# The VectorE-computed key-tile exponentials in attention: Horner scratch buffer, issue slots and split of their weighted sums

A Trainium2 kernel in raw Bass, reviewed for correctness before it was run.

## The reference

~~~python
import numpy as np
import jax
import jax.numpy as jnp
def _softmax(x, axis=-1):
    return jax.nn.softmax(x, axis=axis)
def _gelu(x):
    return jax.nn.gelu(x, approximate=True)
def _silu(x):
    return jax.nn.silu(x)
def _sigmoid(x):
    return jax.nn.sigmoid(x)
def _layernorm(x, axis=-1, eps=1e-05):
    m = jnp.mean(x, axis=axis, keepdims=True)
    v = jnp.var(x, axis=axis, keepdims=True)
    return (x - m) / jnp.sqrt(v + eps)
def _scatter_add(tgt, idx, src, axis=0):
    return tgt.at[idx].add(src)
def _segment_sum(src, seg, n):
    return jax.ops.segment_sum(src, seg, n)
kernel_name = 'mk_prb_d1_jaxref_r4_e2324d'
def setup_inputs(seed: int=0):
    np.random.seed(seed)
    _w = jnp.asarray
    def _L0_attn_setup():
        import jax, jax.numpy as jnp
        import numpy as np
        import math
        N_HEADS = 16
        DIM = 256
        B, S = (2, 512)
        def _split_heads(x, n_heads):
            b, s, d = x.shape
            dh = d // n_heads
            return x.reshape(b, s, n_heads, dh).transpose(0, 2, 1, 3)
        key = jax.random.key(seed)
        ks = jax.random.split(key, 9)
        std = 0.02
        inp = {'query': jax.random.normal(ks[0], (B, S, DIM), dtype=jnp.float32), 'mask': jnp.ones((B, S), dtype=jnp.int64), 'q_w': jax.random.normal(ks[1], (DIM, DIM), dtype=jnp.float32) * std, 'q_b': jnp.zeros((DIM,), dtype=jnp.float32), 'k_w': jax.random.normal(ks[2], (DIM, DIM), dtype=jnp.float32) * std, 'k_b': jnp.zeros((DIM,), dtype=jnp.float32), 'v_w': jax.random.normal(ks[3], (DIM, DIM), dtype=jnp.float32) * std, 'v_b': jnp.zeros((DIM,), dtype=jnp.float32), 'out_w': jax.random.normal(ks[4], (DIM, DIM), dtype=jnp.float32) * std, 'out_b': jnp.zeros((DIM,), dtype=jnp.float32)}
        return inp
    _L0_attn_in = _L0_attn_setup()
    def _L0_ffn_setup():
        import jax, jax.numpy as jnp
        import numpy as np
        FP8_MAX = 448.0
        def quant_fp8(x):
            amax = jnp.max(jnp.abs(x)).astype(jnp.float32)
            scale = jnp.minimum(FP8_MAX / jnp.maximum(amax, 1e-12), FP8_MAX)
            x_fp8 = jnp.clip(x * scale, -FP8_MAX, FP8_MAX).astype(jnp.float8_e4m3fn)
            return (x_fp8, 1.0 / scale)
        key = jax.random.key(seed)
        k1, k2, k3 = jax.random.split(key, 3)
        B, S, IN, OUT = (4, 2048, 256, 256)
        input = jax.random.normal(k1, (B, S, IN), dtype=jnp.float32)
        bound = 1.0 / np.sqrt(IN)
        weight = jax.random.uniform(k2, (OUT, IN), dtype=jnp.float32, minval=-bound, maxval=bound)
        bias = jax.random.uniform(k3, (OUT,), dtype=jnp.float32, minval=-bound, maxval=bound)
        return {'input': input, 'weight': weight, 'bias': bias}
    _L0_ffn_in = _L0_ffn_setup()
    _d = {'L0_attn_query': _L0_attn_in['query'], 'L0_attn_mask': _L0_attn_in['mask'], 'L0_attn_q_w': _L0_attn_in['q_w'], 'L0_attn_q_b': _L0_attn_in['q_b'], 'L0_attn_k_w': _L0_attn_in['k_w'], 'L0_attn_k_b': _L0_attn_in['k_b'], 'L0_attn_v_w': _L0_attn_in['v_w'], 'L0_attn_v_b': _L0_attn_in['v_b'], 'L0_attn_out_w': _L0_attn_in['out_w'], 'L0_attn_out_b': _L0_attn_in['out_b'], 'L0_ffn_weight': _L0_ffn_in['weight'], 'L0_ffn_bias': _L0_ffn_in['bias']}
    _x0 = _d['L0_attn_query']
    _d['L0_attn_query'] = jax.random.normal(jax.random.fold_in(jax.random.key(seed), 1), (1, 4096, 256), dtype=_x0.dtype)
    del _x0
    return _d
def reference(L0_attn_query, L0_attn_mask, L0_attn_q_w, L0_attn_q_b, L0_attn_k_w, L0_attn_k_b, L0_attn_v_w, L0_attn_v_b, L0_attn_out_w, L0_attn_out_b, L0_ffn_weight, L0_ffn_bias):
    def _L0_attn_ref(query, mask, q_w, q_b, k_w, k_b, v_w, v_b, out_w, out_b):
        import jax, jax.numpy as jnp
        import numpy as np
        import math
        N_HEADS = 16
        DIM = 256
        B, S = (2, 512)
        def _split_heads(x, n_heads):
            b, s, d = x.shape
            dh = d // n_heads
            return x.reshape(b, s, n_heads, dh).transpose(0, 2, 1, 3)
        b, s, d = query.shape
        h = N_HEADS
        dh = d // h
        scale = math.sqrt(dh)
        q = _split_heads(query @ q_w.T + q_b, h) / scale
        k = _split_heads(query @ k_w.T + k_b, h)
        v = _split_heads(query @ v_w.T + v_b, h)
        scores = jnp.einsum('bhqd,bhkd->bhqk', q, k)
        attn = jax.nn.softmax(scores.astype(jnp.float32), axis=-1).astype(query.dtype)
        ctx = jnp.einsum('bhqk,bhkd->bhqd', attn, v)
        ctx = ctx.transpose(0, 2, 1, 3).reshape(b, s, d)
        out = ctx @ out_w.T + out_b
        return out
    def _L0_ffn_ref(input, weight, bias):
        import jax, jax.numpy as jnp
        import numpy as np
        FP8_MAX = 448.0
        def quant_fp8(x):
            amax = jnp.max(jnp.abs(x)).astype(jnp.float32)
            scale = jnp.minimum(FP8_MAX / jnp.maximum(amax, 1e-12), FP8_MAX)
            x_fp8 = jnp.clip(x * scale, -FP8_MAX, FP8_MAX).astype(jnp.float8_e4m3fn)
            return (x_fp8, 1.0 / scale)
        prev_shape = input.shape
        x2d = input.reshape(-1, weight.shape[1])
        w_fp8, w_scale = quant_fp8(weight)
        x_fp8, x_scale = quant_fp8(x2d)
        acc = jnp.matmul(x_fp8.astype(jnp.float32), w_fp8.astype(jnp.float32).T)
        out2d = (acc * (x_scale * w_scale) + bias).astype(jnp.bfloat16)
        out = out2d.reshape(*prev_shape[:-1], weight.shape[0]).astype(input.dtype)
        return out
    x = L0_attn_query
    xn = _layernorm(x, axis=-1)
    x = x + _L0_attn_ref(xn, L0_attn_mask, L0_attn_q_w, L0_attn_q_b, L0_attn_k_w, L0_attn_k_b, L0_attn_v_w, L0_attn_v_b, L0_attn_out_w, L0_attn_out_b) + _L0_ffn_ref(xn, L0_ffn_weight, L0_ffn_bias)
    return x
_drawn_inputs = setup_inputs
def setup_inputs(seed=0):
    import zlib
    import numpy as np
    out = dict(_drawn_inputs(seed))
    spreads = {'L0_attn_q_b': (0.0, 0.8),
     'L0_attn_k_b': (0.0, 0.8),
     'L0_attn_v_b': (0.0, 0.316),
     'L0_attn_out_b': (0.0, 0.1)}
    factors = {'L0_attn_q_w': 8.0, 'L0_attn_k_w': 8.0, 'L0_attn_v_w': 8.0}
    for name, (base, spread) in spreads.items():
        noise = np.random.default_rng([zlib.crc32(name.encode()), seed]).standard_normal(out[name].shape)
        drawn = base * np.exp(spread * noise) if base else spread * noise
        out[name] = jnp.asarray(drawn.astype(out[name].dtype))
    for name, factor in factors.items():
        out[name] = (out[name] * factor).astype(out[name].dtype)
    return out
~~~

## The kernel before

This version passed the check below.

Parts that the change does not touch are left out, as marked.

~~~python
from contextlib import ExitStack
import concourse.bass as bass
from concourse import mybir
ALU = mybir.AluOpType
ACT = mybir.ActivationFunctionType
AX = mybir.AxisListType
F32 = mybir.dt.float32
BF16 = mybir.dt.bfloat16
F32R = mybir.dt.float32r
I32 = mybir.dt.int32
P = 128
HEADS = 16
EPS = 1e-5
FP8_MAX = 448.0
FP8_MIN_NORMAL = 2.0 ** -6
ROUND_TO_3_BITS = 1.5 * 2.0 ** 20
EXPONENT_BITS = 0x7F800000
PARTS = 2
Q_TERMS = (0, 0, 1)
K_TERMS = (0, 1, 0)
TERMS = len(Q_TERMS)
GROUPS = 2
GROUP = 64
OVERFLOW_MARGIN = 2.0 ** 10
HEADROOM = 16.0
LOG2E = 1.4426950408889634
ONE_BITS = 0x3F800000
MANTISSA_BITS = 0x007FFFFF
EXP_BIAS = 1013270912.0
POLY = (-0.1511656492948532, 12.309608459472656, 23.089841842651367, 37.712982177734375)
LEAD = 3
WIDE = 2
BUFS = 3
RING = 16
VCOLS = 32
def program(nc, x, wq, bq, wk, bk, wv, bv, wo, bo, wf, bf, out):
    _, S, D = x.shape
    DH = D // HEADS
    KD = D // P
    NT = S // P
    CHUNK = 512
    CT = CHUNK // P
    NCH = S // CHUNK
    QB = 4
    UQ = QB * CHUNK
    UNITS = S // UQ
    KT = S // P
    STEPS = UNITS * KT
    UT = UQ // P
    KROWS = TERMS * DH
    STACK = KROWS + PARTS
    UG = UQ // GROUPS
    GT = UG // P
    LOADS = 16 * GROUPS * TERMS
    ROW_LOADS = 16 * GROUPS * PARTS
    D_ROWS = (KT // 2 - 1, KT - 1)
    A_ROWS = [kt for kt in range(KT) if kt not in D_ROWS]
    D_SLOTS = ((2, 4, 6, 14), (16, 24, 30, 36))
    D_SUM = ((23, 27), (51, 53))
    HALF = 2 * CHUNK
    MAX_SLOTS, MAX_TURN = (38, 40), 48
    UT4 = QB * len(A_ROWS)
    UE = UT4 // WIDE
    HT, HE = UNITS * UT4, UNITS * UE
    AK = CHUNK // UT
    SCALE = float(DH) ** -0.5
    UNIT = LOG2E * 2.0 ** 23
    NH1 = HEADS + 1
    assert (KD, UNITS, DH, KROWS, RING % WIDE, HT % RING, HE % BUFS, UT4 % WIDE) == (2, 2, 16, 48, 0, 0, 0, 0)
    q_dram = nc.dram_tensor("q_parts", [PARTS, NH1 * DH, S], F32, kind="Internal").ap()
    k_dram = nc.dram_tensor("k_parts", [PARTS, NH1 * DH, S], F32, kind="Internal").ap()
    xnT_dram = nc.dram_tensor("xnT_copy", [P, KD, S], F32, kind="Internal").ap()
    with ExitStack() as ctx:
        def sb(name, shape, dt=F32):
            return ctx.enter_context(nc.sbuf_tensor(name, shape, dt))
        def sem(name):
            return ctx.enter_context(nc.semaphore(name))
        x_all = sb("x_all", [P, NT, D])
        xn_all = sb("xn_all", [P, NT, D])
        ctx_all = xn_all
# ... lines 81 to 98 left out
        out_scale = sb("out_scale", [P, 1])
        powers = sb("powers", [P, HALF])
        bits = sb("bits", [P, HALF])
        PART_WORDS = PARTS * CHUNK
        parts = {2 + i: t.rearrange("p (a c) -> p a c", a=PARTS) for i, t in enumerate((powers, bits))}
        q_st = sb("q_st", [P, S // GROUPS])
        k_st = sb("k_st", [P, S])
        q_mm, k_mm = q_st.bitcast(F32R), k_st.bitcast(F32R)
        q_top, k_top = (t.bitcast(BF16).rearrange("p (c two) -> p c two", two=2)[:, :, 1] for t in (q_st, k_st))
        v_st = sb("v_st", [P, KT, VCOLS])
        probs = sb("probs", [P, RING * CHUNK])
        xnc = [probs[:, i * CT * D:(i + 1) * CT * D].rearrange("p (t d) -> p t d", t=CT) for i in range(2)]
        xnTc = [probs[:, (2 + i) * CT * D:(3 + i) * CT * D].rearrange("p (k c) -> p k c", k=KD) for i in range(2)]
        xnT_again = [probs[:, i * CT * D:(i + 1) * CT * D].rearrange("p (k c) -> p k c", k=KD) for i in range(4)]
        for at, i in enumerate((4, 5, 0, 1)):
            words = probs[:, 4 * CT * D + at * PART_WORDS:4 * CT * D + (at + 1) * PART_WORDS]
            parts[i] = words.rearrange("p (a c) -> p a c", a=PARTS)
        mcol = sb("mcol", [P, UT])
        mpart = sb("mpart", [P, S // CHUNK])
        neg = sb("neg", [P, P // UT, UT])
        neg_full = sb("neg_full", [P, UT])
        neg_row = sb("neg_row", [PARTS * UT, P])
        o_sb = sb("o_sb", [P, CHUNK])
        o_junk = sb("o_junk", [P, CHUNK])
        o_inf = sb("o_inf", [P, UNITS * HEADS])
        rden = sb("rden", [P, UT])
        all_ok = sb("all_ok", [P, 2])
        flag = sb("flag", [1, 1], I32)
        xq = w_sb["f"][:, :, :].rearrange("p k n -> p (k n)")
        qt = [sb("qt0", [P, CHUNK]), sb("qt1", [P, CHUNK]), o_junk]
        x8T = sb("x8T", [P, KD, S], BF16)
        w8T = sb("w8T", [P, KD, D], BF16)
        ctxT = xnTc[0]
        y_sb = [parts[2 + i][:, 0, :].bitcast(BF16)[:, 0:CHUNK] for i in range(2)]
        res = [o_sb, o_junk]
        o_out = [qt[0], qt[1]]
        banks = ctx.enter_context(nc.psum_tensor("banks", [P, 8, CHUNK], F32))
        acc = banks[:, 6, :]
        misc = banks[:, 7, :]
        x_in = [sem("x_in_first"), sem("x_in_rest")]
        q_scaled = sem("q_scaled")
        w_in = {n: sem(f"w_in_{n}") for n in "qkvof"}
        bias_in = sem("bias_in")
        consts = sem("consts")
        ln_chain = sem("ln_chain")
        var_ready = sem("var_ready")
        root_ready = sem("root_ready")
        xn_first = sem("xn_first")
        xn_ready = sem("xn_ready")
        amax_ready = sem("amax_ready")
        amax_shared = sem("amax_shared")
# ... lines 150 to 175 left out
        GROUPS_OUT = NT // CT
        OUT_ORDER = [g for u in range(UNITS) for g in range(GROUPS_OUT) if g % UNITS == u]
        FLAG_AT = 5
        class Pass:
            def __init__(self, tag, full):
# ... lines 181 to 186 left out
                self.exp_done = sem(f"{tag}_exp_done")
                self.pv_done = sem(f"{tag}_pv_done")
                self.acc_free = sem(f"{tag}_acc_free")
                self.misc_full = sem(f"{tag}_misc_full")
# ... lines 191 to 195 left out
                self.d_chain = sem(f"{tag}_d_chain")
                self.d_ready = sem(f"{tag}_d_ready")
                self.max_links = 2 + full * UT
                self.sum_links = 2 if full else 3
                self.head_links = UNITS * (self.max_links + self.sum_links)
                self.sums_written = [HEADS * self.head_links + self.max_links
                                     - (UNITS - 1 - u) * (self.max_links + self.sum_links) for u in range(UNITS)]
                self.max_jobs = UT * (S // CHUNK) if full else 1
                self.unit_jobs = QB * len(D_ROWS) + self.max_jobs + 1
                self.head_jobs = UNITS * self.unit_jobs
        first = Pass("a", False)
        second = Pass("b", True)
        LO_0, SAVED_0, V_0 = 4, 16, 4
        EXP_0 = 2 * HE
        PV_0 = STEPS
        ACC_0 = 1
        OUT_0 = 16
        FIRST_MAX = (3, 4)
        TURN_FIRST = 5
        def bank_of(o, par):
            return banks[:, 2 + 2 * par + o, :]
        def buffer_of(o, par, n=None):
            return 2 * (par if n is None else n % 3) + o
        def saved_in_half_1(i, uses):
            return SAVED_0 + (32 * (NCH // 2) if i < 4 else 0) + 16 * uses
        def exp_of(tile):
            return tile // WIDE
        SUM_ORDER = []
        for e in range(UE):
            SUM_ORDER += [(e, i, None, None, kt) for i, kt in enumerate(A_ROWS) if exp_of(QB * i + QB - 1) == e]
            SUM_ORDER += [(e, None, d, half, D_ROWS[d]) for d in range(len(D_ROWS)) for half in range(2)
                          if D_SUM[d][half] == e]
        WHOLE = [(i, d) for _, i, d, half, _ in SUM_ORDER if half != 0]
        SUM_OF_A = {i: pos for pos, (i, _) in enumerate(WHOLE) if i is not None}
        SUM_OF_D = {d: pos for pos, (_, d) in enumerate(WHOLE) if d is not None}
        def ring_user(tile):
            before, t = divmod(tile - RING, HT)
            u, r = divmod(t, UT4)
            return before * STEPS + u * KT + SUM_OF_A[r // QB]
        tok = "(t p) d -> p t d"
        x_v = x.rearrange("b s d -> (b s) d").rearrange(tok, p=P)
        out_v = out.rearrange("b s d -> (b s) d").rearrange(tok, p=P)
        block = ctx.enter_context(nc.Block())
        @block.sync
        def _(sp):
            wn = {"q": wq, "k": wk, "v": wv, "o": wo, "f": wf}
            def load_w(n):
                sp.dma_start(w_sb[n][:, :, :], wn[n].rearrange("(k p) n -> p k n", p=P)).then_inc(w_in[n], 16)
            def load_x(t0, t1, s):
                sp.dma_start(x_all[:, t0:t1, :], x_v[:, t0:t1, :]).then_inc(s, 16)
            for t in range(0, 8, 2):
                load_x(t, t + 2, x_in[0])
            load_w("q")
            load_w("k")
# ... lines 250 to 270 left out
            for c in (first, second):
                sp.sem_inc(c.exp_done, EXP_0)
                sp.sem_inc(c.pv_done, PV_0)
                sp.sem_inc(c.acc_free, ACC_0)
            def save_parts(n, cc, par, half):
                cols = bass.ds(cc * CHUNK + par * UQ, CHUNK)
                for o in range(2):
                    if o or half:
                        sp.wait_ge(lo_done, n * 2 + (LO_0 + o + 1 + half * 2 * NCH))
                    i = buffer_of(o, par, n if half else None)
                    buf, saved = parts[i], parts_saved[i]
                    dram = (q_dram, k_dram)[o][:, :, cols].rearrange("a r c -> r a c")
                    sp.dma_start(dram[half * P:(half + 1) * P], buf[:, :, :]).then_inc(saved, 16)
                    if half == 0:
# ... lines 285 to 318 left out
            def load_k(c, head, half):
                rows, cols = bass.ds(head * DH, DH), slice(half * (S // 2), (half + 1) * (S // 2))
                for i_term, i in enumerate(K_TERMS):
                    for g in range(GROUPS):
                        at = g * GROUP + i_term * DH
                        sp.dma_start(k_st[at:at + DH, cols], k_dram[i, rows, cols]).then_inc(c.k_in[half], 16)
            def load_rows(c, u, count):
                sp.wait_ge(c.row_ready, count)
# ... lines 327 to 350 left out
            for i in range(6):
                sp.wait_ge(parts_saved[i], saved_in_half_1(i, len(range(i // 2, NCH, 3))))
            def attend(c):
                if c.full:
                    load_first_head(c)
                    load_rows(c, 0, 1)
                with sp.Fori(0, HEADS) as h:
                    nxt = sp.snap(h + 1)
                    if not c.full:
                        sp.wait_ge(xq_used, h + 1)
                        half_cols = xnT_dram.rearrange("p k s -> p (k s)")
# ... lines 362 to 366 left out
                    load_k(c, nxt, 0)
                    if not c.full:
                        load_rows(c, 0, h * 2 + 3)
                    sp.wait_ge(c.st_done, h * HE + HE)
# ... lines 371 to 378 left out
            def outputs(again):
                ok = None
                for i, g in enumerate(OUT_ORDER):
                    n = again * GROUPS_OUT + i
                    if not again and i == FLAG_AT + 1:
                        sp.wait_ge(flag_ready, 1)
                        ok = sp.value_load(flag[0:1, 0:1], min_val=0, max_val=P)
# ... lines 386 to 403 left out
        def _(pool):
# ... lines 405 to 429 left out
            RMAX = bass.bass_isa.ReduceOp.max
# ... lines 431 to 433 left out
            def attend(c):
                with pool.Fori(0, HEADS) as h:
                    for half in range(2):
                        pool.wait_ge(c.pv_done, h * STEPS + (PV_0 - STEPS) + KT + (half + 1) * (KT // 2))
                        rows = slice(half * (KT // 2), (half + 1) * (KT // 2))
                        src = v_all.rearrange("p (c u i) d -> p u c i d", u=UNITS, i=CT)[:, half]
                        pool.tensor_copy(v_st[:, rows, 0:DH].rearrange("p (c i) d -> p c i d", i=CT),
                                         src[:, :, :, bass.ds(h * DH, DH)]).then_inc(c.v_in[half], 1)
# ... lines 442 to 448 left out
        def _(act):
# ... lines 450 to 471 left out
            def group(cc, last):
                if not last:
                    root(cc + 1)
                for par in range(2):
                    n = cc * 2 + par
                    high(n, cc, par, 0, 0)
                    high(n, cc, par, 1, 0)
                    if not (last and par):
                        copy_turned(n + 1, 1 - par, cc * 16 + (SAVED_0 + 16 * par))
            with act.Fori(0, NCH // 2 - 1) as cc:
# ... lines 482 to 485 left out
            for n in range(NCH):
                for o in range(2):
                    high(NCH + n, None, n % 2, o, 1)
            for i in (4, 5, 0, 1):
                act.wait_ge(parts_saved[i], saved_in_half_1(i, len(range(i // 2, NCH, 3))))
            def attend(c):
                def exps(h, e):
# ... lines 493 to 495 left out
                    used = max(ring_user(i) for i in range(tile, tile + WIDE))
                    act.wait_ge(c.pv_done, h * STEPS + (PV_0 + used + 1))
                    bank = WIDE * (e % BUFS)
                    act.activation(probs[:, at:at + WIDE * CHUNK].rearrange("p (t c) -> p t c", t=WIDE),
# ... lines 500 to 528 left out
        def _(dve):
# ... lines 530 to 534 left out
            def make_scale(i):
                g, r, s, inv = (fscale[:, i, j:j + 1] for j in range(4))
                link(dve.tensor_scalar(g, amax_all[:, i:i + 1], 1e-12, None, ALU.max))
                link(dve.reciprocal(r, g))
                link(dve.tensor_scalar(s, r, FP8_MAX, FP8_MAX, ALU.mult, ALU.min))
                link(dve.reciprocal(inv, s))
            def quantise(dst, src, s, step):
                y, c, r = (t[:, :] for t in qt)
                step(dve.tensor_scalar(y, src, s, None, ALU.mult))
                step(dve.tensor_scalar(c.bitcast(I32), y.bitcast(I32), EXPONENT_BITS, None, ALU.bitwise_and))
                step(dve.tensor_scalar(c, c, FP8_MIN_NORMAL, ROUND_TO_3_BITS, ALU.max, ALU.mult))
                step(dve.tensor_tensor(r, y, c, ALU.add))
                step(dve.tensor_tensor(y, r, c, ALU.subtract))
                return dve.tensor_scalar(dst, y, FP8_MAX, -FP8_MAX, ALU.min, ALU.max)
            LN_LINKS = 8
# ... lines 550 to 559 left out
            def normalise_rows(g):
# ... lines 561 to 565 left out
                step(dve.tensor_tensor(ln[:, 3, :], even[:, :, 2], odd[:, :, 2], ALU.add))
                dve.tensor_scalar(ln[:, 5, :], ln[:, 1, :], 0.5, None, ALU.mult)
                dve.tensor_tensor(ln[:, 4, :], ln[:, 2, :], ln[:, 2, :], ALU.mult)
                step(dve.tensor_scalar(ln[:, 3, :], ln[:, 3, :], 1.0 / D, EPS, ALU.mult, ALU.add))
# ... lines 570 to 577 left out
                for i in range(8):
                    tile = bass.ds(g * 8 + i, 1)
                    last = dve.tensor_scalar(xn_all[:, tile, :], x_all[:, tile, :], ln[:, 5, i:i + 1],
                                             ln[:, 4, i:i + 1], ALU.subtract, ALU.mult)
                    if i == CT - 1 and isinstance(g, int) and g == 0:
                        last.then_inc(xn_first, 1)
                last.then_inc(xn_ready, 1)
                assert done[0] == LN_LINKS
            def remainders(n, par, half, outputs=(0, 1)):
                for o in outputs:
                    buf = parts[buffer_of(o, par, n - NCH if half else None)]
                    dve.wait_ge(hi_done, n * 2 + (o + 1))
                    dve.scalar_tensor_tensor(out=buf[:, 1, :].bitcast(F32R), in0=bank_of(o, par),
# ... lines 591 to 627 left out
            QUANT_STEPS = 6
            D_STEPS = 5
            qn = [0]
            def attend(c):
                MAX_LINKS, SUM_LINKS, HEAD_LINKS = c.max_links, c.sum_links, c.head_links
# ... lines 633 to 668 left out
                def take_sums(h, u, link0):
                    dve.wait_ge(c.pv_done, h * STEPS + (PV_0 + (u + 1) * KT))
                    dve.transpose(o_sb[:, :], acc).then_inc(c.acc_free, 1)
                    dve.wait_ge(c.acc_free, h * 2 + (u + 1 + ACC_0))
                    if not c.full:
                        chain(dve.scalar_tensor_tensor(out=o_junk[:, :], in0=o_sb[:, :], scalar=OVERFLOW_MARGIN,
                                                       in1=zeros[:, :].to_broadcast([P, CHUNK]), op0=ALU.mult,
                                                       op1=ALU.mult, accum_out=o_inf[:, bass.ds(h * 2 + u, 1)]),
                              link0 + 1)
                def d_exponentials(h, u, d, half, job):
                    done = (u * len(D_ROWS) + d) * 2 + half
                    steps = h * (UNITS * len(D_ROWS) * 2 * D_STEPS) + done * D_STEPS
                    words, tops = bits.bitcast(I32), powers.bitcast(I32)
                    result = d_probs[:, half * HALF:(half + 1) * HALF]
                    if d or half:
                        dve.wait_ge(c.d_ready, h * (UNITS * len(D_ROWS) * 2) + done)
                    for i in range(2):
                        dve.wait_ge(c.misc_full, job + (i + 1))
                        dve.tensor_scalar(words[:, i * CHUNK:(i + 1) * CHUNK], misc, -EXP_BIAS, EXP_BIAS,
                                          ALU.max, ALU.add).then_inc(c.misc_free, 1)
                    dve.wait_ge(c.misc_free, job + 2)
                    dve.tensor_scalar(tops[:, :], words[:, :], EXPONENT_BITS, None, ALU.bitwise_and
                                      ).then_inc(c.d_chain, 1)
                    dve.wait_ge(c.d_chain, steps + 1)
                    dve.tensor_scalar(words[:, :], words[:, :], MANTISSA_BITS, ONE_BITS, ALU.bitwise_and,
                                      ALU.bitwise_or).then_inc(c.d_chain, 1)
                    dve.wait_ge(c.d_chain, steps + 2)
                    if d and not half:
                        dve.wait_ge(c.pv_done, h * STEPS + (PV_0 + u * KT + SUM_OF_D[d - 1] + 1))
                    dve.scalar_tensor_tensor(out=result, in0=bits[:, :], scalar=POLY[0], in1=bits[:, :],
                                             op0=ALU.add, op1=ALU.mult).then_inc(c.d_chain, 1)
                    for j in (1, 2):
                        dve.wait_ge(c.d_chain, steps + (2 + j))
                        dve.scalar_tensor_tensor(out=result, in0=result, scalar=POLY[j], in1=bits[:, :],
                                                 op0=ALU.add, op1=ALU.mult).then_inc(c.d_chain, 1)
                    dve.wait_ge(c.d_chain, steps + D_STEPS)
                    dve.scalar_tensor_tensor(out=result, in0=result, scalar=POLY[3], in1=powers[:, :],
                                             op0=ALU.add, op1=ALU.mult).then_inc(c.d_ready, 1)
                def normalise(h, u, link0):
                    sums = o_sb[:, :].rearrange("p (t v) -> p t v", v=VCOLS)
                    chain(dve.reciprocal(rden[:, :], sums[:, :, DH]), link0 + 1)
                    dst = ctx_all.rearrange("p (c u i) d -> p c u i d", u=UNITS, i=CT)
                    for cc in range(NCH // 2):
                        tiles = slice(cc * CT, (cc + 1) * CT)
                        last = dve.tensor_tensor(dst[:, cc, u, :, bass.ds(h * DH, DH)], sums[:, tiles, 0:DH],
                                                 rden[:, tiles].unsqueeze(2).to_broadcast([P, CT, DH]), ALU.mult)
                    last.then_inc(c.chain, 1)
                if not c.full:
                    for n in range(NCH):
                        if n == TURN_FIRST:
                            dve.wait_ge(c.misc_free, c.max_jobs)
                            negate(0)
                        remainders(NCH + n, n % 2, 1, (0,))
                        if n == TURN_FIRST:
                            to_rows(c.max_jobs)
                        remainders(NCH + n, n % 2, 1, (1,))
                        if n == FIRST_MAX[-1]:
                            some_maxima(0)
# ... lines 727 to 733 left out
                    for i in (2, 3):
                        dve.wait_ge(parts_saved[i], saved_in_half_1(i, len(range(i // 2, NCH, 3))))
                    quantise_weight()
                else:
                    maxima(0, 0)
                JOB0 = c.max_jobs + 1
                with dve.Fori(0, HEADS) as h:
                    job = h * c.head_jobs + JOB0
                    lk = h * HEAD_LINKS + MAX_LINKS
                    neg_count[0] = h * 2 + 2
                    for d in range(len(D_ROWS)):
                        for half in range(2):
                            d_exponentials(h, 0, d, half, job + (QB * d + 2 * half))
                    maxima(job + QB * len(D_ROWS), lk)
                    take_sums(h, 0, lk + MAX_LINKS)
                    normalise(h, 0, lk + (MAX_LINKS + SUM_LINKS - 2))
                    job = job + c.unit_jobs
                    for d in range(len(D_ROWS)):
                        for half in range(2):
                            d_exponentials(h, 1, d, half, job + (QB * d + 2 * half))
                    neg_count[0] = h * 2 + 3
                    lk = lk + (MAX_LINKS + SUM_LINKS)
                    maxima(job + QB * len(D_ROWS), lk)
                    if not c.full:
                        dve.wait_ge(xq_in, h * 16 + 16)
                        qn[0] = 0
                        def qstep(ins):
                            qn[0] += 1
                            ins.then_inc(quant_chain, 1)
                            dve.wait_ge(quant_chain, h * QUANT_STEPS + qn[0])
                        quantise(x8T[:, :, :].rearrange("p k s -> p (k s)")[:, bass.ds(h * CHUNK, CHUNK)], xq,
                                 fscale[:, 0, 2:3], qstep).then_inc(xq_used, 1)
                        two = x_all[:, bass.ds(h * 2, 2), :]
                        qstep(dve.tensor_tensor(two, two, bo_sb[:, :, :], ALU.add))
                    take_sums(h, 1, lk + MAX_LINKS)
                    normalise(h, 1, lk + (MAX_LINKS + SUM_LINKS - 2))
                dve.wait_ge(c.chain, HEADS * HEAD_LINKS + MAX_LINKS)
            def outputs(again):
                ok = None
                for i, g in enumerate(OUT_ORDER):
                    n = again * GROUPS_OUT + i
                    if not again and i == FLAG_AT + 1:
                        dve.wait_ge(flag_ready, 1)
                        ok = dve.value_load(flag[0:1, 0:1], min_val=0, max_val=P)
                    for b in range(2):
                        dve.wait_ge(out_ready, n * 2 + (b + 1))
                        dve.wait_ge(ffn_done, n * 2 + (b + 1))
# ... lines 781 to 783 left out
                    for b in range(2):
# ... lines 785 to 791 left out
                        dve.tensor_tensor(o_out[b][:, :], res[b][:, :], y_sb[b], ALU.add).then_inc(out_ready, 1)
                    if not again and i == FLAG_AT:
                        dve.wait_ge(flag_sum, 1)
                        dve.tensor_copy(flag[0:1, 0:1], misc[0:1, 0:1]).then_inc(flag_ready, 1)
                return ok
            attend(first)
            link(dve.tensor_reduce(all_ok[:, 0:1], o_inf[:, :], AX.X, ALU.add))
            dve.tensor_scalar(all_ok[:, 1:2], all_ok[:, 0:1], 0.0, None, ALU.is_equal).then_inc(flag_ok, 1)
            ok = outputs(0)
            with dve.If(ok < P):
# ... lines 802 to 810 left out
        def _(pe):
# ... lines 812 to 843 left out
            def group(cc, last):
                for par in range(2):
                    n = cc * 2 + par
                    pe.wait_ge(xT_ready, n * 2 + 2)
                    project(n, par, 0, xnTc[par])
                    if not (last and par):
                        turn(n + 1, 1 - par)
                    project_v(n, par)
# ... lines 852 to 857 left out
            def attend(c):
# ... lines 859 to 861 left out
                def max_part(u, g, job, count, ready=True):
                    if g == 0:
                        misc_job(job, ready)
                    else:
                        pe.wait_ge(c.max_half, count)
                    rows = slice(g * GROUP, g * GROUP + KROWS)
                    for t in range(GT):
                        at, to = u * UG + t * P, (g * GT + t) * AK
# ... lines 870 to 872 left out
                def all_max_jobs(u, job0, loads, first_unit=False):
                    for s in (c.q_in[u], *c.k_in):
                        pe.wait_ge(s, loads)
                    for i in range(UT):
                        g, t = divmod(i, GT)
                        rows, at = slice(g * GROUP, g * GROUP + KROWS), u * UG + t * P
                        for kb in range(S // CHUNK):
                            if i or kb or not first_unit:
                                pe.wait_ge(c.misc_free, job0 + (i * (S // CHUNK) + kb))
                            pe.matmul(misc, q_mm[rows, at:at + P], k_mm[rows, kb * CHUNK:(kb + 1) * CHUNK],
                                      start=True, stop=True).then_inc(c.misc_full, 1)
                def turn_maxima(job, count):
                    misc_job(job, True)
                    pe.wait_ge(c.neg_ready, count)
                    pe.transpose(misc[:, 0:P], neg[:, :, :].rearrange("p a t -> p (a t)"), ident[:, :]).then_inc(c.misc_full, 1)
                def scores(h, e, before_unit=None):
                    nxt, e = divmod(e, HE)
                    u, r0 = e // UE, e % UE * WIDE
                    if r0 == 0:
                        if before_unit:
                            before_unit(u, nxt)
                        pe.wait_ge(c.row_in[u], h * ROW_LOADS + ROW_LOADS * (1 + nxt))
                        pe.wait_ge(c.q_in[u], h * LOADS + LOADS * (1 + nxt))
                    pe.wait_ge(c.exp_done, h * HE + (EXP_0 + nxt * HE + e - BUFS + 1))
                    for r in range(r0, r0 + WIDE):
                        i, qb = divmod(r, QB)
                        if u == 0 and r % (UT4 // 2) == 0:
                            pe.wait_ge(c.k_in[r // (UT4 // 2)], h * LOADS + LOADS * (1 + nxt))
                        last = score_tile(banks[:, WIDE * (e % BUFS) + r - r0, :], A_ROWS[i], u, qb)
                    last.then_inc(c.st_done, 1)
                def score_tile(out, kt, u, qb):
                    blocks = q_mm[:, u * UG:(u + 1) * UG].rearrange("k (c j x) -> k j c x", j=QB // GROUPS, x=P)
                    rows = slice(qb % GROUPS * GROUP, qb % GROUPS * GROUP + STACK)
                    return pe.matmul(out, k_mm[rows, kt * P:(kt + 1) * P], blocks[rows, qb // GROUPS],
                                     start=True, stop=True)
                def d_scores(h, u, d, qb, job):
                    pe.wait_ge(c.misc_free, job)
                    if u == 0 and qb == 0:
                        pe.wait_ge(c.k_in[D_ROWS[d] // (KT // 2)], h * LOADS + LOADS)
                    score_tile(misc, D_ROWS[d], u, qb).then_inc(c.misc_full, 1)
                def weighted_sum(h, u, n):
                    e, i, d, half, kt = SUM_ORDER[n]
                    first_one, last_one = n == 0, n == len(SUM_ORDER) - 1
                    if first_one:
                        pe.wait_ge(c.acc_free, h * 2 + (u + ACC_0))
                    if u == 0 and kt in (0, KT // 2):
                        pe.wait_ge(c.v_in[kt // (KT // 2)], h + 1)
                    if d is None:
                        pe.wait_ge(c.exp_done, h * HE + (EXP_0 + u * UE + exp_of(QB * i + QB - 1) + 1))
                        for qb in range(QB):
                            at = (u * UT4 + QB * i + qb) % RING * CHUNK
                            last = pe.matmul(banks[VCOLS * qb:VCOLS * (qb + 1), 6, :], v_st[:, kt, :],
                                             probs[:, at:at + CHUNK], start=first_one, stop=last_one,
                                             tile_position=(0, VCOLS * qb))
                    else:
                        cols = slice(half * (CHUNK // 2), (half + 1) * (CHUNK // 2))
                        pe.wait_ge(c.d_ready, h * (UNITS * len(D_ROWS) * 2) + (u * len(D_ROWS) + d + 1) * 2)
                        for qb in range(QB):
                            last = pe.matmul(banks[VCOLS * qb:VCOLS * (qb + 1), 6, cols], v_st[:, kt, :],
                                             d_probs[:, qb * CHUNK:(qb + 1) * CHUNK][:, cols], start=False,
                                             stop=False, tile_position=(0, VCOLS * qb))
                    if half != 0:
                        last.then_inc(c.pv_done, 1)
                if c.full:
                    all_max_jobs(0, 0, LOADS, True)
                    pe.wait_ge(c.misc_free, c.max_jobs)
                    turn_maxima(c.max_jobs, 1)
                else:
                    for n in range(NCH):
                        pe.wait_ge(xT_back[n % 4], 16 * (n // 4 + 1))
                        project(NCH + n, n % 2, 1, xnT_again[n % 4], (0,))
                        if n == TURN_FIRST:
                            turn_maxima(c.max_jobs, 1)
                        project(NCH + n, n % 2, 1, xnT_again[n % 4], (1,))
                        if n in FIRST_MAX:
                            g = FIRST_MAX.index(n)
                            if g == 0:
                                pe.wait_ge(c.q_in[0], LOADS)
                                pe.wait_ge(c.k_in[0], LOADS)
                                pe.wait_ge(v_done, V_0 + 2 * NCH)
                            max_part(0, g, 0, 1, ready=False)
                JOB0 = c.max_jobs + 1
                for e in range(LEAD):
                    if e in (1, 2) and not c.full:
                        pe.wait_ge(lo_done, LO_0 + 4 * NCH - 2 * (2 - e))
                    scores(0, e)
                def one_head(h):
                    D_JOBS = QB * len(D_ROWS)
                    job_of = [h * c.head_jobs + (JOB0 + u * c.unit_jobs) for u in range(UNITS)]
                    jobs = {}
                    for u in range(UNITS):
                        for d, slots in enumerate(D_SLOTS):
                            for qb, e in enumerate(slots):
                                jobs[u * UE + e] = (
                                    lambda u=u, d=d, qb=qb: d_scores(h, u, d, qb, job_of[u] + (QB * d + qb)))
                        if not c.full:
                            for g, e in enumerate(MAX_SLOTS):
                                jobs[u * UE + e] = lambda u=u, g=g: max_part(1 - u, g, job_of[u] + D_JOBS, h * 2 + (2 + u))
# ... lines 971 to 976 left out
                    for e in range(HE):
                        if c.full or h < HEADS - 1 or e + LEAD < HE:
                            scores(h, e + LEAD, maximum_first if c.full else None)
                        u = e // UE
                        if not c.full and e % UE == MAX_SLOTS[0]:
                            pe.wait_ge(c.q_in[1 - u], h * LOADS + LOADS * (1 + u))
                            pe.wait_ge(c.k_in[0], h * LOADS + LOADS * (1 + u))
                        if e in jobs:
                            jobs[e]()
                        for n, entry in enumerate(SUM_ORDER):
                            if entry[0] == e % UE:
                                weighted_sum(h, u, n)
# ... lines 989 to 995 left out
            def outputs(c, again):
                for i, g in enumerate(OUT_ORDER):
                    n, u = again * GROUPS_OUT + i, g % UNITS
                    if not again and i == FLAG_AT:
                        pe.wait_ge(c.misc_free, HEADS * c.head_jobs + c.max_jobs + 1)
                        pe.wait_ge(flag_ok, 1)
                        pe.matmul(misc[0:1, 0:1], all_ok[:, 1:2], ones[:, :], start=True, stop=True).then_inc(flag_sum, 1)
                    if i % (GROUPS_OUT // UNITS) == 0:
                        pe.wait_ge(c.chain, c.sums_written[u])
                    for b in range(2):
# ... lines 1006 to 1044 left out
_INS = ["L0_attn_query", "L0_attn_q_w", "L0_attn_q_b", "L0_attn_k_w", "L0_attn_k_b", "L0_attn_v_w", "L0_attn_v_b",
        "L0_attn_out_w", "L0_attn_out_b", "L0_ffn_weight", "L0_ffn_bias"]
def kernel(**inputs):
# ... lines 1048 to 1053 left out
    for name in _INS:
# ... lines 1055 to 1059 left out
        args.append(nc.dram_tensor(f"in_{name}_dram", a.shape, _mybir.dt.from_np(a.dtype), kind="ExternalInput").ap())
    shape = inputs["L0_attn_query"].shape
    args.append(nc.dram_tensor("out_0_dram", shape, _mybir.dt.float32, kind="ExternalOutput").ap())
# ... lines 1063 to 1066 left out
~~~

## The change

Two of the 32 key tiles per query unit get their exponentials from a VectorE polynomial instead of the ScalarE. The change evaluates that polynomial in a separate `horner` buffer, sharing its bytes with the quantiser's `qt` scratch, so that only the last multiply touches `d_probs` and the wait for the earlier key tile's sum moves to that last step. The PE's weighted sum over each such tile is cut from two column pieces into four, spread over the slots in `D_SUM`, so that less extra PE work falls into any one slot. `D_SLOTS` is shifted to fit, and `WHOLE` counts a tile as summed at its last piece.

~~~diff
--- before.py
+++ after.py
@@ -54,10 +54,11 @@
     LOADS = 16 * GROUPS * TERMS
     ROW_LOADS = 16 * GROUPS * PARTS
     D_ROWS = (KT // 2 - 1, KT - 1)
     A_ROWS = [kt for kt in range(KT) if kt not in D_ROWS]
-    D_SLOTS = ((2, 4, 6, 14), (16, 24, 30, 36))
-    D_SUM = ((23, 27), (51, 53))
+    D_SLOTS = ((2, 4, 6, 14), (16, 26, 30, 36))
+    D_PIECES = 4
+    D_SUM = ((25, 27, 29, 31), (49, 51, 53, 55))
     HALF = 2 * CHUNK
     MAX_SLOTS, MAX_TURN = (38, 40), 48
     UT4 = QB * len(A_ROWS)
     UE = UT4 // WIDE
@@ -124,9 +125,10 @@
         rden = sb("rden", [P, UT])
         all_ok = sb("all_ok", [P, 2])
         flag = sb("flag", [1, 1], I32)
         xq = w_sb["f"][:, :, :].rearrange("p k n -> p (k n)")
-        qt = [sb("qt0", [P, CHUNK]), sb("qt1", [P, CHUNK]), o_junk]
+        horner = sb("horner", [P, HALF])
+        qt = [horner[:, 0:CHUNK], horner[:, CHUNK:HALF], o_junk]
         x8T = sb("x8T", [P, KD, S], BF16)
         w8T = sb("w8T", [P, KD, D], BF16)
         ctxT = xnTc[0]
         y_sb = [parts[2 + i][:, 0, :].bitcast(BF16)[:, 0:CHUNK] for i in range(2)]
@@ -222,11 +224,11 @@
             return tile // WIDE
         SUM_ORDER = []
         for e in range(UE):
             SUM_ORDER += [(e, i, None, None, kt) for i, kt in enumerate(A_ROWS) if exp_of(QB * i + QB - 1) == e]
-            SUM_ORDER += [(e, None, d, half, D_ROWS[d]) for d in range(len(D_ROWS)) for half in range(2)
-                          if D_SUM[d][half] == e]
-        WHOLE = [(i, d) for _, i, d, half, _ in SUM_ORDER if half != 0]
+            SUM_ORDER += [(e, None, d, piece, D_ROWS[d]) for d in range(len(D_ROWS)) for piece in range(D_PIECES)
+                          if D_SUM[d][piece] == e]
+        WHOLE = [(i, d) for _, i, d, piece, _ in SUM_ORDER if piece in (None, D_PIECES - 1)]
         SUM_OF_A = {i: pos for pos, (i, _) in enumerate(WHOLE) if i is not None}
         SUM_OF_D = {d: pos for pos, (_, d) in enumerate(WHOLE) if d is not None}
         def ring_user(tile):
             before, t = divmod(tile - RING, HT)
@@ -692,18 +694,18 @@
                     dve.wait_ge(c.d_chain, steps + 1)
                     dve.tensor_scalar(words[:, :], words[:, :], MANTISSA_BITS, ONE_BITS, ALU.bitwise_and,
                                       ALU.bitwise_or).then_inc(c.d_chain, 1)
                     dve.wait_ge(c.d_chain, steps + 2)
-                    if d and not half:
-                        dve.wait_ge(c.pv_done, h * STEPS + (PV_0 + u * KT + SUM_OF_D[d - 1] + 1))
-                    dve.scalar_tensor_tensor(out=result, in0=bits[:, :], scalar=POLY[0], in1=bits[:, :],
+                    dve.scalar_tensor_tensor(out=horner[:, :], in0=bits[:, :], scalar=POLY[0], in1=bits[:, :],
                                              op0=ALU.add, op1=ALU.mult).then_inc(c.d_chain, 1)
                     for j in (1, 2):
                         dve.wait_ge(c.d_chain, steps + (2 + j))
-                        dve.scalar_tensor_tensor(out=result, in0=result, scalar=POLY[j], in1=bits[:, :],
+                        dve.scalar_tensor_tensor(out=horner[:, :], in0=horner[:, :], scalar=POLY[j], in1=bits[:, :],
                                                  op0=ALU.add, op1=ALU.mult).then_inc(c.d_chain, 1)
                     dve.wait_ge(c.d_chain, steps + D_STEPS)
-                    dve.scalar_tensor_tensor(out=result, in0=result, scalar=POLY[3], in1=powers[:, :],
+                    if d and not half:
+                        dve.wait_ge(c.pv_done, h * STEPS + (PV_0 + u * KT + SUM_OF_D[d - 1] + 1))
+                    dve.scalar_tensor_tensor(out=result, in0=horner[:, :], scalar=POLY[3], in1=powers[:, :],
                                              op0=ALU.add, op1=ALU.mult).then_inc(c.d_ready, 1)
                 def normalise(h, u, link0):
                     sums = o_sb[:, :].rearrange("p (t v) -> p t v", v=VCOLS)
                     chain(dve.reciprocal(rden[:, :], sums[:, :, DH]), link0 + 1)
@@ -755,8 +757,9 @@
                     lk = lk + (MAX_LINKS + SUM_LINKS)
                     maxima(job + QB * len(D_ROWS), lk)
                     if not c.full:
                         dve.wait_ge(xq_in, h * 16 + 16)
+                        dve.wait_ge(c.d_ready, (h + 1) * (UNITS * len(D_ROWS) * 2))
                         qn[0] = 0
                         def qstep(ins):
                             qn[0] += 1
                             ins.then_inc(quant_chain, 1)
@@ -910,9 +913,9 @@
                     if u == 0 and qb == 0:
                         pe.wait_ge(c.k_in[D_ROWS[d] // (KT // 2)], h * LOADS + LOADS)
                     score_tile(misc, D_ROWS[d], u, qb).then_inc(c.misc_full, 1)
                 def weighted_sum(h, u, n):
-                    e, i, d, half, kt = SUM_ORDER[n]
+                    e, i, d, piece, kt = SUM_ORDER[n]
                     first_one, last_one = n == 0, n == len(SUM_ORDER) - 1
                     if first_one:
                         pe.wait_ge(c.acc_free, h * 2 + (u + ACC_0))
                     if u == 0 and kt in (0, KT // 2):
@@ -924,15 +927,15 @@
                             last = pe.matmul(banks[VCOLS * qb:VCOLS * (qb + 1), 6, :], v_st[:, kt, :],
                                              probs[:, at:at + CHUNK], start=first_one, stop=last_one,
                                              tile_position=(0, VCOLS * qb))
                     else:
-                        cols = slice(half * (CHUNK // 2), (half + 1) * (CHUNK // 2))
+                        cols = slice(piece * (CHUNK // D_PIECES), (piece + 1) * (CHUNK // D_PIECES))
                         pe.wait_ge(c.d_ready, h * (UNITS * len(D_ROWS) * 2) + (u * len(D_ROWS) + d + 1) * 2)
                         for qb in range(QB):
                             last = pe.matmul(banks[VCOLS * qb:VCOLS * (qb + 1), 6, cols], v_st[:, kt, :],
                                              d_probs[:, qb * CHUNK:(qb + 1) * CHUNK][:, cols], start=False,
                                              stop=False, tile_position=(0, VCOLS * qb))
-                    if half != 0:
+                    if piece in (None, D_PIECES - 1):
                         last.then_inc(c.pv_done, 1)
                 if c.full:
                     all_max_jobs(0, 0, LOADS, True)
                     pe.wait_ge(c.misc_free, c.max_jobs)
~~~

## The check

The check is the build for the chip, then a run in the instruction-level simulator with its race detector on. The run must end, and the outputs must be finite and agree with the reference within bounds. The ways it can end:

A. it passes
B. a data race: two accesses to the same memory (SBUF, PSUM or DRAM) that nothing orders, a PSUM bank conflict among them
C. a semaphore race: a wait that different increments can meet, or an increment or clear that is not ordered with a wait and can change what the wait sees
D. deadlock or hang: instructions wait on each other for ever, whether the build finds the cycle, the simulator stops, or the run times out
E. NaN or inf turns up in an output or on the way
F. wrong values: finite, but they differ from the reference by more than the check allows
G. a read of memory that was never written or still holds another tile's data, or an access out of bounds
H. the build refuses the kernel: no space, an operand or instruction that the hardware rules do not allow, or a check of the builder such as low-precision accumulation
I. the chip stops the program with an error

## The review, before the run

**Order of the sums.** With `UT4 = 120` and `WIDE = 2`, A row i is summed in slot e = 2i + 1. `A_ROWS` skips 15 and 31, so i = 14 is kt 14 (slot 29) and i = 15 is kt 16 (slot 31). Within a slot, `SUM_ORDER` puts the A entry before the D piece.

- Before: D row 15 ended in slot 27, after A rows 0..13. Its place in `WHOLE` was 14, followed by kt 14 at place 15. The first 16 increments of `pv_done` in a unit therefore covered exactly kt 0..15.
- After: its last piece is in slot 31, behind kt 16. The first 16 increments cover kt 0..14 and kt 16. Row 15 gives increment 17.

**`v_st`, the least trusted place.** GpSimd refills it with `pool.wait_ge(c.pv_done, h * STEPS + (PV_0 - STEPS) + KT + (half + 1) * (KT // 2))`. For half 0 this is h·64 + 48. Take off the initial 64: for h = 1 the value is 112, which is head 0's 48th increment, the 16th of unit 1. That increment now belongs to the last matmul of kt 16.

Pool then writes `v_st[:, 0:16, 0:DH]`, row 15 included. The PE goes straight on to piece 3 of D row 15, four matmuls that read `v_st[:, kt, :]` with kt = 15. The only wait in front of them is `c.d_ready`; nothing orders them against Pool's copy in either direction. The threshold was not adjusted; it needs 17 sums, or the last piece must come before kt 16. The write and the reads are unordered for every h ≥ 1. Half 1 waits for all 64 sums of the head and is safe.

**`probs` ring.** `ring_user` derives its count from `SUM_OF_A`, so it follows the new order. Exp e needs a row summed no later than slot e − 7, so there is no cycle.

**`d_probs`.** The d = 1 result waits for `SUM_OF_D[0] + 1` = 17, which is after all four pieces. Reuse across units is covered by the full `pv_done` wait in `take_sums`. Each piece waits for both halves through `d_ready`.

**`horner`.** Each Horner step waits on `d_chain` (five increments per call, `D_STEPS = 5`). The next call waits on `d_ready`, or comes after `take_sums`. The quantiser's writes follow the new `d_ready` wait at 8(h + 1), which matches eight increments per head. The quantiser's last read precedes the `two` add in the same queue, and that add's `quant_chain` increment is awaited.

`o_out` aliases `horner`. A second pass could reuse it, but only inside `If(ok < P)`, after the VectorE's waits on both `out_saved` semaphores, and ordinary inputs should not enter that branch.

**Deadlock.** Slot 30 (d = 1, qb 2) needs only qb 1's evacuation, which precedes the polynomial. Slot 36 needs d = 1 half 0 to finish, which needs slot 31. Slots 38, 40 and 48 follow. No cycle, and no two jobs share a slot.

**PSUM.** The pieces write disjoint 128-column ranges of bank 6 with `start=False`, after the slot-1 A row has opened all 512 columns. The group ends at slot 59. `misc` traffic keeps its counts.

**Build and space.** `horner` takes the same 4 KiB as `qt0` and `qt1` together. Slicing an AP again is already done with `parts`.

**Numerics.** The polynomial and the operand order are unchanged. If the PE loads row 15 before Pool reaches it, the values may even come out right, but the two accesses stay unordered.

Chances: A 5, B 87, C 1, D 1, E 0, F 3, G 1, H 2, I 0.

Forecast: B.

## The result

The version failed with a data race.

~~~text
RaceCondition: Single-core race (core 0)
WRITE(v_st) without proper synchronization with prior op READ(v_st) which is PE instruction #663, but this WRITE is only synchronized with PE instructions through #659.
Prior Instruction I-10014 :  PE Matmult out=[dt.float32@banks_set+396672:[[4096, 32], [1, 128]]] in=[dt.float32@d_probs_set+1920:[[2048, 128], [1, 128]], dt.float32@v_st_set+480:[[1024, 128], [1, 32]]] start_tensor_calc=False stop_tensor_calc=False tile_size=(128, 32) tile_position=(0, 96)  update:S[a_pv_done]++1
Current Instruction I-662 :  PL TensorCopy out=[dt.float32@v_st_set:[[1024, 128], [32, 16], [1, 16]]] in=[dt.float32@v_all_set:R[Pool_tmp_667][[8192, 128], [2048, 4], [256, 4], [1, 16]]]  update:S[a_v_in0]++1
~~~

## The repair

A later version passed the same check. Against the failing version:

~~~diff
--- before.py
+++ after.py
@@ -224,18 +224,20 @@
             return tile // WIDE
         SUM_ORDER = []
         for e in range(UE):
             SUM_ORDER += [(e, i, None, None, kt) for i, kt in enumerate(A_ROWS) if exp_of(QB * i + QB - 1) == e]
             SUM_ORDER += [(e, None, d, piece, D_ROWS[d]) for d in range(len(D_ROWS)) for piece in range(D_PIECES)
                           if D_SUM[d][piece] == e]
         WHOLE = [(i, d) for _, i, d, piece, _ in SUM_ORDER if piece in (None, D_PIECES - 1)]
         SUM_OF_A = {i: pos for pos, (i, _) in enumerate(WHOLE) if i is not None}
         SUM_OF_D = {d: pos for pos, (_, d) in enumerate(WHOLE) if d is not None}
+        ROW_AT = [D_ROWS[d] if i is None else A_ROWS[i] for i, d in WHOLE]
+        SUMMED = [1 + max(pos for pos, kt in enumerate(ROW_AT) if kt // (KT // 2) == half) for half in range(2)]
         def ring_user(tile):
             before, t = divmod(tile - RING, HT)
             u, r = divmod(t, UT4)
             return before * STEPS + u * KT + SUM_OF_A[r // QB]
         tok = "(t p) d -> p t d"
         x_v = x.rearrange("b s d -> (b s) d").rearrange(tok, p=P)
         out_v = out.rearrange("b s d -> (b s) d").rearrange(tok, p=P)
         block = ctx.enter_context(nc.Block())
         @block.sync
@@ -430,19 +432,19 @@
                     pool.wait_ge(xn_ready, cc + 2)
                     stage_chunk(n + 2, par)
             RMAX = bass.bass_isa.ReduceOp.max
             pool.wait_ge(amax_ready, 1)
             pool.partition_all_reduce(amax_all[:, :], amax[:, :, 7], P, RMAX).then_inc(amax_shared, 1)
             pool.wait_ge(v_done, V_0 + 2 * NCH)
             def attend(c):
                 with pool.Fori(0, HEADS) as h:
                     for half in range(2):
-                        pool.wait_ge(c.pv_done, h * STEPS + (PV_0 - STEPS) + KT + (half + 1) * (KT // 2))
+                        pool.wait_ge(c.pv_done, h * STEPS + (PV_0 - STEPS) + KT + SUMMED[half])
                         rows = slice(half * (KT // 2), (half + 1) * (KT // 2))
                         src = v_all.rearrange("p (c u i) d -> p u c i d", u=UNITS, i=CT)[:, half]
                         pool.tensor_copy(v_st[:, rows, 0:DH].rearrange("p (c i) d -> p c i d", i=CT),
                                          src[:, :, :, bass.ds(h * DH, DH)]).then_inc(c.v_in[half], 1)
             attend(first)
             pool.wait_ge(flag_ready, 1)
             ok = pool.value_load(flag[0:1, 0:1], min_val=0, max_val=P)
             with pool.If(ok < P):
                 attend(second)
~~~

## Which parts matter

Each of these was run through the same check:

- only the part of the repair at lines 233 to 233 (from `def ring_user(tile):`) of the failing version: failed with a data race, as before

## Why

**The count.** S = 4096 gives `KT` = 32 and `STEPS` = 64. `PV_0 = STEPS`, so `pv_done` starts 64 ahead. Pool refills rows 0..15 of `v_st` after

`pool.wait_ge(c.pv_done, h * STEPS + (PV_0 - STEPS) + KT + (half + 1) * (KT // 2))`

For h = 0, half 0 this is 48, already met. For h = 1 it is 112, which is head 0's 48th increment: all 32 of unit 0 and the first 16 of unit 1. The threshold assumes that the first 16 increments of a unit are key tiles 0..15.

**Before the change.** A row i is summed in slot 2i + 1. Row 15, done by the VectorE, finished in slot 27 after A rows 0..13 and gave increment 15; kt 14 in slot 29 gave increment 16. The assumption held.

**After it.** `D_SUM` begins `(25, 27, 29, 31)`, and `pv_done` rises for that row only at its last piece: `if piece in (None, D_PIECES - 1)`. Slot 31 also holds A row 15, which is kt 16 because `A_ROWS` skips 15. `SUM_ORDER` adds A entries of a slot before D pieces. The increments now run kt 0..14, kt 16, kt 15, so Pool is released one sum too early.

**The message.** The prior read is at `v_st_set+480`, and 480 / 32 is row 15. Its other input is `d_probs_set+1920` = 3·512 + 3·128, so qb 3 and piece 3. `tile_position=(0, 96)` agrees with qb 3, and the update of `a_pv_done` marks the last matmul of the row. The write covers the first 16 words of each of 16 rows, 32 words apart, from offset 0 and updates `a_v_in0`: Pool's copy for half 0. PE #663 against "through #659" leaves four instructions, which fits the four matmuls of piece 3 after the last matmul of kt 16. The only wait at their head is on `c.d_ready`, which does not concern Pool. The message does not tell the head; by the count, h = 1 is the first trip that can race.

**The repair.** `ROW_AT` lists the key tile of each increment. `SUMMED[half]` is one more than the last position of any tile in that half. Here it is 17 for half 0 and 32 for half 1. Pool's wait becomes `KT + SUMMED[half]`, 113 for h = 1, which is the increment on the last matmul of row 15. That is a real cure: every read of rows 0..15 for the old head precedes that increment in the PE's program order. Half 1's threshold does not change.

The part with the two definitions alone failed as before, which is expected, since nothing reads them. The line that removes the race is Pool's wait; the definitions only supply its number. The wait line alone was not run and would name something undefined. Writing 17 by hand for half 0, or ending row 15's pieces before kt 16, should serve too (not run).

The `horner` buffer, the later `pv_done` wait of the VectorE, the extra `d_ready` wait before the quantiser and `D_SLOTS` have no part in this race; the repair leaves them as they were.

**Not settled.** Whether the race would have changed a value in the simulator is not shown, since the run stopped at the race. The second pass, where `o_out` again aliases `horner`, is also not shown to have run: the later pass does not show that the branch was entered.

## On a chip

The hazard is real on a chip: the Trainium skill's "Trainium Architecture — The Big Picture" says that engines run in parallel and are ordered only by semaphores, and here Pool may put the next head's values into row 15 while the PE still has to load it. Finite but wrong sums could follow for the last 128 columns of some or all of the four query blocks of unit 1. How often Pool would win is not shown; few matmuls remain after its release, so the values may often come out right.

## The review in hindsight

The forecast was right in letter and in cause. The step that decided it was listing the increments of `pv_done` by key tile, before and after, and not only counting them: "After: its last piece is in slot 31, behind kt 16." It then took a consumer whose threshold was written as a plain number of tiles and falls in the middle of a unit, worked it out for h = 1 (112), and found that this is kt 16's increment with four reads of row 15 still to come. The tool's row offset 480, piece 3 and gap of four instructions agree with that.

It also separated consumers that follow the new order, `ring_user` and `SUM_OF_D`, from Pool's wait, which does not. Its remedy, "it needs 17 sums", is the value that `SUMMED[0]` takes in the repair. No real flaw shows in the decisive part.

## What to carry to other kernels

When a change reorders the work behind a counting semaphore, list which item each increment stands for, and check every wait on it, on every engine. A total that stays the same proves nothing about a wait in the middle of the sequence. Waits derived from the order table follow a reordering; a threshold written as a plain count such as `(half + 1) * (KT // 2)` does not, so derive it from the same table, as the passing version does, and check again that no wait closes a cycle.
